# A change to a kernel

A Trainium2 kernel in raw Bass. Each change is traced through the code before it is run; then its result is given, and at the end why.

## The inputs

From the reference program:

~~~python
kernel_name = 'mk_seq_postln_d2_jaxref_r4_7f6b8a'
~~~

The reference program's inputs, by name, type and shape:

~~~text
L0_attn_x: float32 [2, 1024, 512]
L0_attn_wq: float32 [512, 512]
L0_attn_wk: float32 [512, 512]
L0_attn_wv: float32 [512, 512]
L0_attn_wo: float32 [512, 512]
L0_attn_lambda_q1: float32 [16]
L0_attn_lambda_k1: float32 [16]
L0_attn_lambda_q2: float32 [16]
L0_attn_lambda_k2: float32 [16]
L0_attn_subln_w: float32 [32]
L0_ffn_gate_w: int32 [2048, 512]
L0_ffn_gate_scale: float32 [2048]
L0_ffn_up_w: int32 [2048, 512]
L0_ffn_up_scale: float32 [2048]
L0_ffn_down_w: int32 [512, 2048]
L0_ffn_down_scale: float32 [512]
L1_attn_Wq: float32 [512, 512]
L1_attn_Wk: float32 [128, 512]
L1_attn_Wv: float32 [128, 512]
L1_attn_Wo: float32 [512, 512]
L1_attn_lambda_q1: float32 [16]
L1_attn_lambda_k1: float32 [16]
L1_attn_lambda_q2: float32 [16]
L1_attn_lambda_k2: float32 [16]
L1_attn_ln_w: float32 [32]
L1_ffn_weight: float32 [512, 512]
L1_ffn_scale_weight: float32 [512]
L1_ffn_bias: float32 [512]
~~~

## The kernel

This version passes the check below. Parts that the changes do not touch are left out, as marked.

~~~python
import math
from contextlib import ExitStack
import concourse.bass as bass
from concourse import mybir
F32 = mybir.dt.float32
BF16 = mybir.dt.bfloat16
I32 = mybir.dt.int32
ALU = mybir.AluOpType
ACT = mybir.ActivationFunctionType
AX = mybir.AxisListType
ds = bass.ds
P = 128
B, T, D = 2, 1024, 512
TOK = B * T
KD = D // P
CH = 512
NCH = TOK // CH
NT = TOK // P
HD = 16
VD = 2 * HD
NH = D // VD
KV_HEADS = 4
PARTS = 3
FFN = 2048
FT = FFN // P
Q_PART = [0, 0, 0, 1, 1, 2]
K_PART = [0, 1, 2, 0, 1, 0]
SROWS = len(Q_PART) * HD
FROWS = SROWS + 2
KT = T // P
QC = T // CH
QPC = CH // P
HEADS = B * NH
FFN_W = 2 * KD * FFN + FT * D
FFN_SLICE = 4096
EPS = 1e-5
LAMBDA_INIT = 0.8 - 0.6 * math.exp(-0.3 * 12)
MASKED = -1e30
# ... lines 39 to 44 stand in the diff
        self.name, self.k_dims, self.v_dims, self.causal = name, k_dims, v_dims, causal
        self.k_subs = k_dims // HD // NH if k_dims == D else 1
        self.steps = [(qc, kt, max(0, kt - QPC * qc) * P if causal else 0)
                      for qc in range(QC) for kt in range(QPC * (qc + 1) if causal else KT)]
        self.units = []
        for sub in range(2):
            for qt in range(KT):
                keys = (qt + 1) * P if causal else T
                for kc in range(-(-keys // CH)):
# ... lines 54 to 91 stand in the diff
    def k_stack(self, n):
        return n if self.k_subs == 2 else n // 2
L0 = Layer("l0", D, D, False)
L1 = Layer("l1", D // 4, D // 4, True)
def qkv_phase(nc, L, xT_d, w_d, q_stack_d, k_stack_d, v_sb):
    names = ["wq", "wk", "wv"]
    widths = [D, L.k_dims, L.v_dims]
    q_tiles, k_tiles = D // P, L.k_dims // P
    MT = q_tiles + k_tiles
    with ExitStack() as ctx:
        sb = lambda n, s, d: ctx.enter_context(nc.sbuf_tensor(f"{L.name}_{n}", s, d))
        ps = lambda n, s, d: ctx.enter_context(nc.psum_tensor(f"{L.name}_{n}", s, d))
        sem = lambda n: ctx.enter_context(nc.semaphore(f"{L.name}_{n}"))
        w = [sb(f"{n}_sb", [P, KD, x], F32) for n, x in zip(names, widths)]
        xc = sb("xc", [P, 2, KD, CH], F32)
        part = [[sb(f"part{r}{i}", [P, CH], BF16) for i in range(PARTS)] for r in range(2)]
        rest = [sb(f"rest{r}", [P, CH], F32) for r in range(2)]
        p_qk = ps("p_qk", [P, 2, CH], F32)
        p_v = ps("p_v", [P, 2, CH], F32)
# ... lines 111 to 114 left out
        block = ctx.enter_context(nc.Block())
        @block.sync
        def _(sp):
            with sp.Fori(0, NCH // 2, 1) as j:
                for par in range(2):
                    for m in range(MT):
# ... lines 121 to 123 left out
                        bat, tin = j, par * CH
                        sp.wait_ge(part3, (j * 2 + par) * MT + m + 1)
                        for g in range(len(Q_PART)):
                            i = (Q_PART if is_q else K_PART)[g]
                            subs = P // HD
                            mm = m if is_q else m - q_tiles
                            per_batch = (D if is_q else L.k_dims) // HD
                            out = dst[ds(bat * per_batch + mm * subs, subs), g * HD:(g + 1) * HD, tin:tin + CH]
# ... lines 132 to 134 left out
        @block.gpsimd
        def _(pool):
            for t, d in zip(w, w_d):
                pool.dma_start(t[:, :, :], d.rearrange("(k p) n -> p k n", p=P)).then_inc(w_in, 16)
            def load(c, par):
                pool.dma_start(xc[:, par, :, :], xT_d.rearrange("(k p) n -> p k n", p=P)[:, :, ds(c * CH, CH)]
                               ).then_inc(x_in[par], 16)
            for par in range(2):
                load(par, par)
            with pool.Fori(0, NCH // 2 - 1, 1) as j:
                for par in range(2):
                    pool.wait_ge(v_done, (2 * j + par + 1) * QPC)
                    load(2 * j + 2 + par, par)
        @block.tensor
        def _(pe):
            pe.wait_ge(w_in, 16 * len(w))
            with pe.Fori(0, NCH // 2, 1) as j:
                for par in range(2):
                    pe.wait_ge(x_in[par], 16 * j + 16)
                    for m in range(MT):
# ... lines 155 to 157 left out
                        for k in range(KD):
                            last = pe.matmul(p_qk[:, u % 2, :], wt[:, k, mm * P:(mm + 1) * P], xc[:, par, k, :],
                                             start=k == 0, stop=k == KD - 1)
                        last.then_inc(qk_done, 1)
                    for t in range(QPC):
                        u = par * QPC + t
                        pe.wait_ge(v_kept, j * (2 * QPC) + max(u - 1, 0))
                        for k in range(KD):
                            last = pe.matmul(p_v[:, u % 2, 0:L.v_dims], xc[:, par, k, t * P:(t + 1) * P],
                                             w[2][:, k, :], start=k == 0, stop=k == KD - 1)
                        last.then_inc(v_done, 1)
        @block.scalar
        def _(act):
            with act.Fori(0, NCH // 2, 1) as j:
                for u in range(2 * MT):
                    n = j * (2 * MT) + u
                    r = u % 2
                    act.wait_ge(qk_done, n + 1)
                    act.wait_ge(stored[r], 16 * len(Q_PART) * (j * MT + u // 2))
                    act.activation(part[r][0][:, :], p_qk[:, r, :], ACT.Copy).then_inc(part1, 1)
                    act.wait_ge(rest1, n + 1)
                    act.activation(part[r][1][:, :], rest[r][:, :], ACT.Copy).then_inc(part2, 1)
                    if u % MT == MT - 1:
                        for t in range(QPC):
                            k = (u // MT) * QPC + t
                            act.wait_ge(v_done, j * (2 * QPC) + k + 1)
                            act.activation(v_sb[:, ds((j * (2 * QPC) + k) * L.v_dims, L.v_dims)],
                                           p_v[:, k % 2, 0:L.v_dims], ACT.Copy).then_inc(v_kept, 1)
        @block.vector
        def _(dve):
            with dve.Fori(0, NCH // 2, 1) as j:
                for u in range(2 * MT):
                    n = j * (2 * MT) + u
                    r = u % 2
                    dve.wait_ge(part1, n + 1)
                    dve.wait_ge(part3, j * (2 * MT) + max(u - 1, 0))
                    dve.tensor_tensor(rest[r][:, :], p_qk[:, r, :], part[r][0][:, :], ALU.subtract).then_inc(rest1, 1)
# ... lines 195 to 200 stand in the diff
    with ExitStack() as ctx:
        sb = lambda n, s, d: ctx.enter_context(nc.sbuf_tensor(f"{L.name}_{n}", s, d))
        ps = lambda n, s, d: ctx.enter_context(nc.psum_tensor(f"{L.name}_{n}", s, d))
        sem = lambda n: ctx.enter_context(nc.semaphore(f"{L.name}_{n}"))
        q = [sb(f"q{i}", [P, 2, T], BF16) for i in range(2)]
        k = [sb(f"k{i}", [P, KS, T], BF16) for i in range(2)]
        v = [sb(f"v{i}", [P, KT, VD], F32) for i in range(2)]
        prob = [sb(f"prob{i}", [P, 2, CH], F32) for i in range(PRING)]
        ones = sb("ones", [P, VD], F32)
        maxima = sb("maxima", [P, 2 * KT, 2], F32)
        shift = sb("shift", [P, 2 * KT], F32)
        shift_parts = sb("shift_parts", [P, 2, 2 * KT], BF16)
        shift_rows = sb("shift_rows", [4 * KT, P], BF16)
        sums = sb("sums", [P, CH], F32)
# ... lines 215 to 235 stand in the diff
                if not first:
                    sp.wait_ge(scored, (n - 1) * S)
                sp.dma_start(q[par][0:SROWS, :, :],
                             q_stack_d[ds(2 * n, 2)].rearrange("s r t -> r s t")).then_inc(q_in[par], 16)
                sp.dma_start(k[par][0:SROWS, :, :],
                             k_stack_d[ds(L.k_stack(n) * KS, KS)].rearrange("s r t -> r s t")
                             ).then_inc(q_in[par], 16)
            def shift_row(n, par):
                sp.wait_ge(shift_copied, n + 1)
                for i in range(2):
                    sp.dma_start(q[par][SROWS + i:SROWS + i + 1, :, :],
                                 shift_rows[2 * KT * i:2 * KT * (i + 1), :]).then_inc(shift_in[par], 16)
            load(0, 0, first=True)
            shift_row(0, 0)
            load(1, 1, first=True)
            shift_row(1, 1)
            with sp.Fori(0, HEADS // 2 - 1, 1) as j:
                for par in range(2):
                    load(2 * j + 2 + par, par)
                    shift_row(2 * j + 2 + par, par)
            for par in range(2):
                sp.wait_ge(shift_in[par], 32 * HEADS // 2)
        @block.gpsimd
        def _(pool):
            def take_v(n, par):
                tiles = v_sb[:, 0:NT * L.v_dims].rearrange("p (t c) -> p t c", c=L.v_dims)
                pool.tensor_copy(v[par][:, :, :], tiles[:, ds((n // NH) * KT, KT), ds(L.v_column(n), VD)]
                                 ).then_inc(v_in, 1)
            if ffn_w is not None:
                for at, src in ffn_src:
                    pool.dma_start(ffn_w[:, at:at + src.shape[1] * src.shape[2]].bitcast(I32), src
                                   ).then_inc(wt_in, 16)
            for par in range(2):
                take_v(par, par)
            with pool.Fori(0, HEADS // 2 - 1, 1) as j:
                for par in range(2):
                    pool.wait_ge(summed, (2 * j + par + 1) * S)
                    take_v(2 * j + 2 + par, par)
            if ffn_w is not None:
# ... lines 275 to 303 stand in the diff
                                     q[par][0:FROWS, sub, qc * CH + off:(qc + 1) * CH], start=True, stop=not diagonal)
                    if diagonal:
                        last = pe.matmul(p_score[:, s % 2, sub, off:off + P], C.ident_b[:, :], C.mask_kq[:, :],
                                         start=False, stop=True)
                last.then_inc(scored, 1)
            def sum_up(n, par, s):
                qc, kt, off = L.steps[s]
                if s == 0:
# ... lines 312 to 378 stand in the diff
            head(HEADS - 2, 0)
# ... lines 380 to 427 stand in the diff
            dve.memset(sums[:, :], 1.0).then_inc(ready, 1)
# ... lines 429 to 442 stand in the diff
        ps = lambda n, s, d: ctx.enter_context(nc.psum_tensor(f"{name}_{n}", s, d))
        sem = lambda n: ctx.enter_context(nc.semaphore(f"{name}_{n}"))
        wo = sb("wo", [P, KD, D], F32)
        wo_in, wo_ready = sem("wo_in"), sem("wo_ready")
        square = sb("square", [P, D], F32)
        mean_sq = sb("mean_sq", [P, NH], F32)
        rms = sb("rms", [P, NH], F32)
        inv_rms = sb("inv_rms", [P, NH], F32)
        normed = [sb(f"normed{i}", [P, D], F32) for i in range(2)]
        normed_T = [sb(f"normed_T{i}", [P, KD, P], F32) for i in range(2)]
        x = [sb(f"x{i}", [P, D], F32) for i in range(2)]
        res = sb("res", [P, D], F32)
        stats = sb("stats", [P, 6], F32)
        mv = sb("mv", [P, 2], F32)
# ... lines 457 to 461 left out
        p_nT = ps("p_nT", [P, 2, KD, P], F32)
        p_o = ps("p_o", [P, 2, D], F32)
        p_yT = ps("p_yT", [P, 2, KD, P], F32)
        x_in = [sem("x_in0"), sem("x_in1")]
        squared, summed, rooted, inverted, scaled = (sem("squared"), sem("summed"), sem("rooted"), sem("inverted"),
                                                     sem("scaled"))
        turned, turned_kept, projected = sem("turned"), sem("turned_kept"), sem("projected")
# ... lines 469 to 472 left out
        block = ctx.enter_context(nc.Block())
        def order(engine, first, second):
# ... lines 475 to 477 left out
            with engine.Fori(0, NT // 2 - 1, 1) as j:
# ... lines 479 to 483 left out
        @block.sync
        def _(sp):
            def load(t, par):
                sp.wait_ge(added, at_least(t, -1))
                sp.dma_start(x[par][:, :], x_d[ds(t * P, P), :]).then_inc(x_in[par], 16)
            def store(t, par):
                sp.wait_ge(y_done, t + 1)
                sp.wait_ge(y_kept, t + 1)
                sp.dma_start(x_out_d[ds(t * P, P), :], y[par][:, :]).then_inc(out[par], 16)
                sp.dma_start(xT_v[:, :, ds(t * P, P)], y_T[par][:, :, :]).then_inc(out[par], 16)
            sp.dma_start(wo[:, :, :], wo_d.rearrange("(k p) n -> p k n", p=P)).then_inc(wo_in, 16)
            order(sp, load, store)
            for par in range(2):
                sp.wait_ge(out[par], 32 * NT // 2)
        @block.gpsimd
        def _(pool):
            pool.wait_ge(wo_in, 16)
            for k in range(KD):
                pool.tensor_scalar(wo[:, k, :], wo[:, k, :], norm_w, 1.0 - LAMBDA_INIT, ALU.mult,
                                   ALU.mult).then_inc(wo_ready, 1)
            if ffn_w is not None:
                for i in range(FFN_W // FFN_SLICE):
                    at = slice(i * FFN_SLICE, (i + 1) * FFN_SLICE)
                    pool.tensor_scalar(ffn_w[:, at], ffn_w[:, at].bitcast(I32), 1.0, -ZERO_POINT, ALU.mult, ALU.add)
        @block.vector
        def _(dve):
            def first(t, par):
                a = attn[:, ds(t * D, D)]
                dve.wait_ge(summed, t)
                dve.tensor_tensor(square[:, :], a, a, ALU.mult).then_inc(squared, 1)
                dve.wait_ge(squared, t + 1)
                dve.wait_ge(rooted, t)
                dve.tensor_reduce(mean_sq[:, :], square[:, :].rearrange("p (h w) -> p h w", w=VD), AX.X,
                                  ALU.add).then_inc(summed, 1)
# ... lines 518 to 521 left out
                dve.wait_ge(turned, at_least(t, -1))
                dve.tensor_tensor(normed[par][:, :].rearrange("p (h w) -> p h w", w=VD),
                                  a.rearrange("p (h w) -> p h w", w=VD),
                                  inv_rms[:, :].unsqueeze(2).to_broadcast([P, NH, VD]), ALU.mult).then_inc(scaled, 1)
            def second(t, par):
# ... lines 527 to 540 left out
                dve.tensor_scalar(y[par][:, :], res[:, :], mv[:, 0:1], rstd[:, 0:1], ALU.subtract,
                                  ALU.mult).then_inc(y_done, 1)
            order(dve, first, second)
        @block.scalar
        def _(act):
            def first(t, par):
                act.wait_ge(summed, t + 1)
                act.wait_ge(inverted, t)
                act.activation(rms[:, :], mean_sq[:, :], ACT.Sqrt, bias=C.eps[:, 0:1], scale=1.0 / VD
                               ).then_inc(rooted, 1)
                act.wait_ge(turned, t + 1)
                act.wait_ge(projected, at_least(t, -1))
                act.activation(normed_T[par][:, :, :], p_nT[:, par, :, :], ACT.Copy).then_inc(turned_kept, 1)
            def second(t, par):
                act.wait_ge(stat2, t + 1)
                act.wait_ge(rstd_done, t)
                act.activation(std[:, :], mv[:, 1:2], ACT.Sqrt, bias=C.eps[:, 0:1]).then_inc(std_done, 1)
                act.wait_ge(y_turned, t + 1)
                act.wait_ge(out[par], 32 * (t // 2))
                act.activation(y_T[par][:, :, :], p_yT[:, par, :, :], ACT.Copy).then_inc(y_kept, 1)
            order(act, first, second)
        @block.tensor
        def _(pe):
            def first(t, par):
                pe.wait_ge(scaled, t + 1)
                pe.wait_ge(turned_kept, at_least(t, -1))
                for i in range(KD):
                    last = pe.transpose(p_nT[:, par, i, :], normed[par][:, i * P:(i + 1) * P], C.ident[:, :])
                last.then_inc(turned, 1)
                pe.wait_ge(turned_kept, t + 1)
                pe.wait_ge(added, at_least(t, -1))
                for i in range(KD):
                    last = pe.matmul(p_o[:, par, :], normed_T[par][:, i, :], wo[:, i, :], start=i == 0,
                                     stop=i == KD - 1)
                last.then_inc(projected, 1)
            def second(t, par):
                pe.wait_ge(y_done, t + 1)
                pe.wait_ge(y_kept, at_least(t, -1))
                for i in range(KD):
                    last = pe.transpose(p_yT[:, par, i, :], y[par][:, i * P:(i + 1) * P], C.ident[:, :])
                last.then_inc(y_turned, 1)
# ... lines 582 to 587 left out
def ffn_phase(nc, wg, wu, wd, h, g_scale, u_scale, d_scale_d, xT_d, x_d, x_out_d, xT_out_d, C):
    name = "ffn"
    with ExitStack() as ctx:
        sb = lambda n, s, d: ctx.enter_context(nc.sbuf_tensor(f"{name}_{n}", s, d))
        ps = lambda n, s, d: ctx.enter_context(nc.psum_tensor(f"{name}_{n}", s, d))
        sem = lambda n: ctx.enter_context(nc.semaphore(f"{name}_{n}"))
        xc = sb("xc", [P, KD, CH], F32)
        h = h.rearrange("p (i n) -> p i n", i=FT)
        d_scale = sb("d_scale", [P, D], F32)
        silu = [sb(f"silu{i}", [P, CH], F32) for i in range(2)]
# ... lines 598 to 606 left out
        p_g = ps("p_g", [P, 2, CH], F32)
        p_u = ps("p_u", [P, 2, CH], F32)
        p_d = ps("p_d", [P, 2, D], F32)
        p_yT = ps("p_yT", [P, 2, KD, P], F32)
        ready, scale_in = sem("ready"), sem("scale_in")
# ... lines 612 to 617 left out
        block = ctx.enter_context(nc.Block())
# ... lines 619 to 622 left out
        def _(sp):
            def store_T(c, base):
                for t in range(QPC):
                    sp.wait_ge(y_kept, base + t + 1)
                    sp.dma_start(xT_ov[:, :, ds(c * CH + t * P, P)], y_T[:, :, :]).then_inc(outT, 16)
            sp.dma_start(d_scale[:, :], d_scale_d.partition_broadcast(P)).then_inc(scale_in, 16)
            with sp.Fori(0, NCH, 1) as c:
                sp.wait_ge(u_done, c * FT)
                sp.dma_start(xc[:, :, :], xT_v[:, :, ds(c * CH, CH)]).then_inc(xT_in, 16)
# ... lines 632 to 640 left out
        def _(pool):
            pool.memset(y[:, :, :], 0.0).then_inc(ready, 1)
        @block.tensor
        def _(pe):
            def turn(base):
                pe.wait_ge(y_done, base)
                for t in range(QPC):
                    pe.wait_ge(y_kept, base if t < 2 else base + t - 1)
                    for i in range(KD):
                        last = pe.transpose(p_yT[:, t % 2, i, :], y[:, t, i * P:(i + 1) * P], C.ident[:, :])
                    last.then_inc(y_turned, 1)
            pe.wait_ge(ready, 1)
            with pe.Fori(0, NCH, 1) as c:
                pe.wait_ge(xT_in, 16 * c + 16)
                for i in range(FT):
                    n = c * FT + i
                    pe.wait_ge(silu_done, c * FT + max(i - 1, 0))
                    for k in range(KD):
                        last = pe.matmul(p_g[:, i % 2, :], wg[:, k, i * P:(i + 1) * P], xc[:, k, :], start=k == 0,
                                         stop=k == KD - 1)
                    last.then_inc(g_done, 1)
                    pe.wait_ge(h_done, c * FT + max(i - 1, 0))
                    for k in range(KD):
                        last = pe.matmul(p_u[:, i % 2, :], wu[:, k, i * P:(i + 1) * P], xc[:, k, :], start=k == 0,
                                         stop=k == KD - 1)
                    last.then_inc(u_done, 1)
                    if i == TURN_AT:
                        turn(c * QPC)
                for t in range(QPC):
                    pe.wait_ge(d_scaled, c * QPC + max(t - 1, 0))
                    for i in range(FT):
                        if t == 0:
                            pe.wait_ge(h_done, c * FT + i + 1)
                        last = pe.matmul(p_d[:, t % 2, :], h[:, i, t * P:(t + 1) * P], wd[:, i, :], start=i == 0,
                                         stop=i == FT - 1)
                    last.then_inc(d_done, 1)
            turn(NCH * QPC)
        @block.scalar
        def _(act):
            def keep_turned(base):
                for t in range(QPC):
                    act.wait_ge(y_turned, base + t + 1)
                    act.wait_ge(outT, 16 * (base + t))
                    act.activation(y_T[:, :, :], p_yT[:, t % 2, :, :], ACT.Copy).then_inc(y_kept, 1)
            with act.Fori(0, NCH, 1) as c:
# ... lines 686 to 695 left out
                act.activation(std[:, :], mv[:, :, 1], ACT.Sqrt, bias=C.eps[:, 0:1]).then_inc(std_done, 1)
            keep_turned(NCH * QPC)
        @block.vector
        def _(dve):
            dve.wait_ge(scale_in, 16)
            with dve.Fori(0, NCH, 1) as c:
                for i in range(FT):
# ... lines 703 to 707 left out
                    dve.scalar_tensor_tensor(out=h[:, i, :], in0=p_u[:, i % 2, :], scalar=u_scale[:, i:i + 1],
                                             in1=silu[i % 2][:, :], op0=ALU.mult, op1=ALU.mult).then_inc(h_done, 1)
                dve.wait_ge(x_in, 16 * c + 16)
                for t in range(QPC):
# ... lines 712 to 714 left out
                    dve.tensor_tensor(down[:, :], p_d[:, t % 2, :], d_scale[:, :], ALU.mult).then_inc(d_scaled, 1)
# ... lines 716 to 730 left out
                for t in range(QPC):
                    dve.tensor_scalar(y[:, t, :], y[:, t, :], mv[:, t, 0:1], rstd[:, t:t + 1], ALU.subtract,
                                      ALU.mult).then_inc(y_done, 1)
def linear_phase(nc, w_d, scale_d, bias_d, xT_d, x_d, out_d, C):
    name = "lin"
    with ExitStack() as ctx:
        sb = lambda n, s, d: ctx.enter_context(nc.sbuf_tensor(f"{name}_{n}", s, d))
        ps = lambda n, s, d: ctx.enter_context(nc.psum_tensor(f"{name}_{n}", s, d))
        sem = lambda n: ctx.enter_context(nc.semaphore(f"{name}_{n}"))
        w = sb("w", [P, KD, D], F32)
        scale_b, bias_b = sb("scale", [P, D], F32), sb("bias", [P, D], F32)
# ... lines 742 to 759 left out
        block = ctx.enter_context(nc.Block())
        xT_v = xT_d.rearrange("(k p) n -> p k n", p=P)
        @block.gpsimd
        def _(pool):
            pool.dma_start(w[:, :, :], w_d.rearrange("(k p) n -> p k n", p=P)).then_inc(w_in, 16)
            with pool.Fori(0, NT // 2, 1) as j:
                for par in range(2):
                    t = 2 * j + par
                    pool.wait_ge(y_done, t)
                    pool.wait_ge(y_done, t + 1)
                    pool.dma_start(out_d[ds(t * P, P), :], y[par][:, :]).then_inc(out[par], 16)
            for par in range(2):
                pool.wait_ge(out[par], 16 * NT // 2)
        @block.sync
        def _(sp):
            sp.dma_start(scale_b[:, :], scale_d.partition_broadcast(P)).then_inc(rows_in, 16)
            sp.dma_start(bias_b[:, :], bias_d.partition_broadcast(P)).then_inc(rows_in, 16)
            with sp.Fori(0, NT // 2, 1) as j:
                for par in range(2):
                    t = 2 * j + par
                    sp.wait_ge(added, 2 * j)
                    sp.dma_start(xT[par][:, :, :], xT_v[:, :, ds(t * P, P)]).then_inc(x_in[par], 16)
                    sp.dma_start(x[par][:, :], x_d[ds(t * P, P), :]).then_inc(x_in[par], 16)
        @block.tensor
        def _(pe):
            pe.wait_ge(w_in, 16)
            with pe.Fori(0, NT // 2, 1) as j:
                for par in range(2):
                    pe.wait_ge(x_in[par], 32 * j + 32)
                    pe.wait_ge(o_scaled, 2 * j)
                    for i in range(KD):
                        last = pe.matmul(p_o[:, par, :], xT[par][:, i, :], w[:, i, :], start=i == 0, stop=i == KD - 1)
                    last.then_inc(o_done, 1)
        @block.scalar
        def _(act):
            with act.Fori(0, NT, 1) as t:
                act.wait_ge(stat2, t + 1)
                act.wait_ge(rstd_done, t)
                act.activation(std[:, :], mv[:, 1:2], ACT.Sqrt, bias=C.eps[:, 0:1]).then_inc(std_done, 1)
        @block.vector
        def _(dve):
            dve.wait_ge(rows_in, 32)
            with dve.Fori(0, NT // 2, 1) as j:
                for par in range(2):
# ... lines 804 to 806 left out
                    dve.tensor_tensor(scaled[:, :], p_o[:, par, :], scale_b[:, :], ALU.mult).then_inc(o_scaled, 1)
# ... lines 808 to 823 left out
                    dve.tensor_scalar(y[par][:, :], res[:, :], mv[:, 0:1], rstd[:, 0:1], ALU.subtract,
                                      ALU.mult).then_inc(y_done, 1)
class Constants:
    pass
def setup_phase(nc, C, lambdas, neg_lambda, norm_ws, norm_w, rows):
    with ExitStack() as ctx:
        sb = lambda n, s, d: ctx.enter_context(nc.sbuf_tensor(f"set_{n}", s, d))
        sem = lambda n: ctx.enter_context(nc.semaphore(f"set_{n}"))
# ... lines 832 to 835 left out
        v_in, w_in, r_in = sem("v_in"), sem("w_in"), sem("r_in")
        blank, c1, c2, c3, c4 = sem("blank"), sem("c1"), sem("c2"), sem("c3"), sem("c4")
        block = ctx.enter_context(nc.Block())
        @block.sync
        def _(sp):
            for l in range(2):
                for e in range(2):
                    for f in range(2):
                        sp.dma_start(vec[:, l, e, f, :], lambdas[l][2 * e + f].partition_broadcast(P)
                                     ).then_inc(v_in, 16)
                for i in range(P // VD):
                    sp.dma_start(norm_w[i * VD:(i + 1) * VD, l:l + 1], norm_ws[l].unsqueeze(1)).then_inc(w_in, 16)
            for dst, src in rows:
                sp.dma_start(dst, src).then_inc(r_in, 16)
            sp.wait_ge(r_in, 16 * len(rows))
            sp.wait_ge(w_in, 16 * 2 * (P // VD))
        @block.gpsimd
        def _(pool):
            for t in (C.ident, C.ident_b, C.mask_qk, C.mask_kq):
                pool.memset(t[:, :], 0.0).then_inc(blank, 1)
            pool.memset(C.eps[:, :], EPS).then_inc(blank, 1)
            pool.wait_ge(blank, 5)
            for t in (C.ident, C.ident_b):
                pool.affine_select(out=t[:, :], in_=t[:, :], compare_op=ALU.not_equal, fill=1.0, base=0,
                                   pattern=[[-1, P]], channel_multiplier=1)
            pool.affine_select(out=C.mask_qk[:, :], in_=C.mask_qk[:, :], compare_op=ALU.is_ge, fill=MASKED, base=0,
                               pattern=[[-1, P]], channel_multiplier=1)
            pool.affine_select(out=C.mask_kq[:, :], in_=C.mask_kq[:, :], compare_op=ALU.is_ge, fill=MASKED, base=0,
                               pattern=[[1, P]], channel_multiplier=-1)
        @block.vector
        def _(dve):
            dve.wait_ge(v_in, 16 * 8)
            dve.tensor_tensor(prod[:, :, :, :], vec[:, :, :, 0, :], vec[:, :, :, 1, :], ALU.mult).then_inc(c1, 1)
            dve.wait_ge(c1, 1)
            dve.tensor_reduce(dots[:, :, :], prod[:, :, :, :], AX.X, ALU.add).then_inc(c2, 1)
            dve.wait_ge(c3, 1)
            for l in range(2):
                dve.scalar_tensor_tensor(out=neg_lambda[l][:, :], in0=lam[:, l, 1:2], scalar=-LAMBDA_INIT,
                                         in1=lam[:, l, 0:1], op0=ALU.add, op1=ALU.subtract)
        @block.scalar
        def _(act):
            act.wait_ge(c2, 1)
            act.activation(lam[:, :, :], dots[:, :, :], ACT.Exp).then_inc(c3, 1)
def program(nc, A, out):
# ... lines 880 to 886 left out
    with ExitStack() as ctx:
        sb = lambda n, s, d: ctx.enter_context(nc.sbuf_tensor(n, s, d))
        C = Constants()
        C.ident = sb("ident", [P, P], F32)
        C.ident_b = sb("ident_b", [P, P], BF16)
        C.mask_qk = sb("mask_qk", [P, P], BF16)
        C.mask_kq = sb("mask_kq", [P, P], BF16)
        C.eps = sb("eps", [P, 1], F32)
# ... lines 895 to 944 left out
~~~

## The check

Each version is built for the chip and then run in the instruction-level simulator with its race detector on. The run must end, and the outputs must be finite and agree with the reference within bounds. A version can fail by a data race, a semaphore race, a deadlock, NaN or inf, wrong values, a read of memory that it has not written, or a refusal by the build. The simulator fills memory that was never written with NaN and refuses most reads of bytes that still belong to an earlier tile. The race detector takes semaphore waits and drains, with what follows from them, as order. Queue order serves between TensorE's matmuls and transposes, except in the row-tile case below; on another engine it does not order a compute instruction's write after an earlier compute instruction's read, whatever the distance. It also counts as data races, when nothing orders them, two engines on one PSUM bank and 32-partition quadrant, reads included; two matmuls from different row tiles of one tiling mode into one bank and quadrant; and two Pool instructions in which different Q7 cores both read or both write the same 16 partitions, the cores being counted from each operand's start partition. A wait on an engine's compute instruction covers its earlier compute instructions. Most reads of SBUF or PSUM bytes last written under another tensor's name are refused, padding included.

## Change 1, to the kernel above

~~~diff
--- before.py
+++ after.py
@@ -39,6 +39,9 @@
 ZERO_POINT = 128.0
 PRING = 4
 FIRST_UNIT, LAST_UNIT, SHIFT_LAG = 0.1, 0.8, 0.06
+TURN_LAG = 1
+RING = 3
+AHEAD = PRING
 UNIT_FIXED = 75
 class Layer:
     def __init__(self, name, k_dims, v_dims, causal):
@@ -54,38 +57,40 @@
                     self.units.append((sub, qt, kc, min(CH, keys - kc * CH)))
         assert len(self.steps) % PRING == 0 and len(self.units) % 2 == 0
         self.qc_last = [max(s for s, x in enumerate(self.steps) if x[0] == qc) for qc in range(QC)]
+        self.ring_first = len(self.units) + 1
+        self.ring_head = len(self.units) + 1 + QC
         self.orders = {has_next: self.order(has_next) for has_next in (False, True)}
     def order(self, has_next):
         S = len(self.steps)
         items = []
-        for s in range(S):
-            width = CH - self.steps[s][2]
-            items.append(("score", s, 2 * width))
-            if s == 1:
+        for s in range(1, S + 1):
+            if s < S or has_next:
+                items.append(("score", s, 2 * (CH - self.steps[s % S][2])))
+            if s == TURN_LAG:
                 items.append(("turn", QC - 1, 0))
-            if s > 0:
-                items.append(("sum", s - 1, 4 * (CH - self.steps[s - 1][2])))
             for qc in range(QC - 1):
-                if s == min(self.qc_last[qc] + 3, S - 1):
+                if s == self.qc_last[qc] + 1 + TURN_LAG:
                     items.append(("turn", qc, 0))
-        items.append(("sum", S - 1, 4 * (CH - self.steps[-1][2])))
+            items.append(("sum", s - 1, 4 * (CH - self.steps[s - 1][2])))
         if not has_next:
             return [x[:2] for x in items]
         work = sum(x[2] for x in items)
         cost = [keys + UNIT_FIXED for _, _, _, keys in self.units]
-        out, done, u, spent = [], 0, 0, 0
+        out, done, u, spent, turned = [], 0, 0, 0, False
         for what, i, weight in items:
+            if (what, i) == ("score", S) and not turned:
+                out.append(("turn_shift", 0))
+                turned = True
             out.append((what, i))
             done += weight
             while u < len(cost) and done >= work * (FIRST_UNIT + (LAST_UNIT - FIRST_UNIT) * spent / sum(cost)):
                 out.append(("max", u))
                 spent += cost[u]
                 u += 1
-            if u == len(cost) and ("turn_shift", 0) not in out and done >= work * (LAST_UNIT + SHIFT_LAG):
+            if u == len(cost) and not turned and done >= work * (LAST_UNIT + SHIFT_LAG):
                 out.append(("turn_shift", 0))
-        assert u == len(cost)
-        if ("turn_shift", 0) not in out:
-            out.append(("turn_shift", 0))
+                turned = True
+        assert u == len(cost) and turned
         return out
     def v_column(self, n):
         return (n % NH) * VD if self.v_dims == D else ((n % NH) // (NH // KV_HEADS)) * VD
@@ -195,6 +200,9 @@
                     dve.wait_ge(part2, n + 1)
                     dve.tensor_tensor(part[r][2][:, :], rest[r][:, :], part[r][1][:, :],
                                       ALU.subtract).then_inc(part3, 1)
+def credit(engine, *semaphores):
+    for semaphore in semaphores:
+        engine.sem_inc(semaphore, AHEAD)
 def attention_phase(nc, L, q_stack_d, k_stack_d, v_sb, attn, neg_lambda, C, ffn_w=None, ffn_src=()):
     S, U = len(L.steps), len(L.units)
     KS = L.k_subs
@@ -215,21 +223,29 @@
         recip = sb("recip", [P, QPC, 2], F32)
         half = sb("half", [P, 2, QPC, VD], F32)
         p_score = ps("p_score", [P, 2, 2, CH], F32)
-        p_max = ps("p_max", [P, 2, CH], F32)
+        p_ring = ps("p_ring", [P, RING, CH], F32)
         p_out = ps("p_out", [P, CH], F32)
-        p_turn = ps("p_turn", [P, QPC, P], F32)
         q_in = [sem("q_in0"), sem("q_in1")]
         shift_in = [sem("shift_in0"), sem("shift_in1")]
         ready = sem("ready")
-        scored, exped, summed = sem("scored"), sem("exped"), sem("summed")
-        max_scored, reduced = sem("max_scored"), sem("reduced")
-        shift_a, shift_b, shift_c = sem("shift_a"), sem("shift_b"), sem("shift_c")
-        shift_turned, shift_copied = sem("shift_turned"), sem("shift_copied")
-        out_copied, out_turned, out_recip, out_scaled, out_kept = (
-            sem("out_copied"), sem("out_turned"), sem("out_recip"), sem("out_scaled"), sem("out_kept"))
-        v_in = sem("v_in")
-        wt_in = sem("wt_in")
+        scored, exped, summed, out_copied = sem("scored"), sem("exped"), sem("summed"), sem("out_copied")
+        filled, freed = sem("filled"), sem("freed")
+        shift_a, shift_b, shift_c, shift_copied = sem("shift_a"), sem("shift_b"), sem("shift_c"), sem("shift_copied")
+        reduced = sem("reduced")
+        out_recip, out_scaled, out_kept = sem("out_recip"), sem("out_scaled"), sem("out_kept")
+        v_in, wt_in = sem("v_in"), sem("wt_in")
         block = ctx.enter_context(nc.Block())
+        def ring_items(n, has_next=True):
+            at = 0
+            for what, i in L.orders[has_next]:
+                if what in ("max", "turn", "turn_shift"):
+                    yield what, i, at
+                    at += 1
+                else:
+                    yield what, i, None
+            assert at == (L.ring_head if has_next else QC)
+        def ring_count(n, at):
+            return at if n is None else L.ring_first + n * L.ring_head + at
         @block.sync
         def _(sp):
             def load(n, par, first=False):
@@ -275,29 +291,31 @@
                 pool.wait_ge(wt_in, 16 * len(ffn_src))
         @block.tensor
         def _(pe):
-            def max_unit(n, par, u):
+            credit(pe, summed)
+            def take_bank(count, at):
+                pe.wait_ge(freed, AHEAD + count - at + max(at - RING + 1, 0))
+            def max_unit(n, par, u, count, at):
                 sub, qt, kc, keys = L.units[u]
+                bank = p_ring[:, at % RING, :]
                 if u == 0:
                     pe.wait_ge(q_in[par], 32 * (n // 2) + 32)
-                if u < 2:
-                    pe.wait_ge(shift_copied, n)
-                pe.wait_ge(reduced, n * U + max(u - 1, 0))
+                take_bank(count, at)
                 diagonal = L.causal and kc == qt // QPC
-                last = pe.matmul(p_max[:, u % 2, 0:keys], q[par][0:SROWS, sub, qt * P:(qt + 1) * P],
+                last = pe.matmul(bank[:, 0:keys], q[par][0:SROWS, sub, qt * P:(qt + 1) * P],
                                  k[par][0:SROWS, sub * (KS - 1), kc * CH:kc * CH + keys], start=True, stop=not diagonal)
                 if diagonal:
-                    last = pe.matmul(p_max[:, u % 2, keys - P:keys], C.ident_b[:, :], C.mask_qk[:, :],
-                                     start=False, stop=True)
-                last.then_inc(max_scored, 1)
-            def turn_shift(n):
+                    last = pe.matmul(bank[:, keys - P:keys], C.ident_b[:, :], C.mask_qk[:, :], start=False, stop=True)
+                last.then_inc(filled, 1)
+            def turn_shift(n, count, at):
                 pe.wait_ge(shift_c, n + 1)
-                pe.transpose(p_max[0:4 * KT, 0, 0:P // 2].bitcast(BF16), shift_parts[:, :, :].rearrange(
-                    "p a b -> p (a b)"), C.ident_b[:, :]).then_inc(shift_turned, 1)
+                take_bank(count, at)
+                pe.transpose(p_ring[0:4 * KT, at % RING, 0:P // 2].bitcast(BF16),
+                             shift_parts[:, :, :].rearrange("p a b -> p (a b)"), C.ident_b[:, :]).then_inc(filled, 1)
             def score(n, par, s):
                 qc, kt, off = L.steps[s]
                 if s == 0:
                     pe.wait_ge(shift_in[par], 32 * (n // 2) + 32)
-                pe.wait_ge(exped, n * S + max(s - 1, 0))
+                pe.wait_ge(exped, AHEAD + n * S + s - 1)
                 for sub in range(2):
                     diagonal = L.causal and kt >= QPC * qc
                     last = pe.matmul(p_score[:, s % 2, sub, off:CH], k[par][0:FROWS, sub * (KS - 1), kt * P:(kt + 1) * P],
@@ -312,67 +330,64 @@
                     pe.wait_ge(v_in, n + 1)
                 first, final = kt == 0, s == L.qc_last[qc]
                 if first:
-                    pe.wait_ge(out_copied, QC * n + qc)
-                pe.wait_ge(exped, n * S + s + 1)
+                    pe.wait_ge(out_copied, AHEAD + QC * n + qc)
+                pe.wait_ge(exped, AHEAD + n * S + s + 1)
                 for sub in range(2):
                     for i, lhs in enumerate((v[par][:, kt, :], ones[:, :])):
                         r0 = (2 * sub + i) * VD
                         last = pe.matmul(p_out[r0:r0 + VD, off:CH], lhs, prob[s % PRING][:, sub, off:CH],
                                          start=first, stop=final)
                 last.then_inc(summed, 1)
-            def turn(count):
-                pe.wait_ge(out_copied, count)
-                pe.wait_ge(out_kept, count)
+            def turn(copied, count, at):
+                pe.wait_ge(out_copied, AHEAD + copied)
+                take_bank(count, at)
                 for i in range(QPC):
-                    last = pe.transpose(p_turn[:, i, :], sums[:, i * P:(i + 1) * P], C.ident[:, :])
-                last.then_inc(out_turned, 1)
+                    last = pe.transpose(p_ring[:, at % RING, i * P:(i + 1) * P], sums[:, i * P:(i + 1) * P],
+                                        C.ident[:, :])
+                last.then_inc(filled, 1)
+            def head(n, par, has_next=True):
+                for what, i, at in ring_items(n, has_next):
+                    if what == "score":
+                        score(*((n, par, i) if i < S else (n + 1, 1 - par, 0)))
+                    elif what == "sum":
+                        sum_up(n, par, i)
+                    elif what == "turn":
+                        turn(QC * n + (0 if i == QC - 1 else i + 1), ring_count(n, at), at)
+                    elif what == "max":
+                        max_unit(n + 1, 1 - par, i, ring_count(n, at), at)
+                    else:
+                        turn_shift(n + 1, ring_count(n, at), at)
+            pe.wait_ge(ready, 5)
+            for u in range(U):
+                max_unit(0, 0, u, u, u)
+            turn_shift(0, U, U)
+            score(0, 0, 0)
+            with pe.Fori(0, HEADS // 2 - 1, 1) as j:
+                for par in range(2):
+                    head(2 * j + par, par)
+            head(HEADS - 2, 0)
+            head(HEADS - 1, 1, has_next=False)
+            turn(QC * HEADS, ring_count(HEADS - 1, QC), QC)
+        @block.scalar
+        def _(act):
+            credit(act, exped, out_copied)
+            def copy_out(n, qc):
+                act.wait_ge(summed, AHEAD + n * S + L.qc_last[qc] + 1)
+                act.wait_ge(out_kept, AHEAD + QC * n + qc + 1)
+                act.activation(sums[:, :], p_out[:, :], ACT.Copy).then_inc(out_copied, 1)
+            def exp(n, i):
+                qc, kt, off = L.steps[i]
+                act.wait_ge(scored, n * S + i + 1)
+                act.wait_ge(summed, AHEAD + n * S + i - PRING + 1)
+                act.activation(prob[i % PRING][:, :, off:CH], p_score[:, i % 2, :, off:CH], ACT.Exp,
+                               scale=HD ** -0.5).then_inc(exped, 1)
             def head(n, par, has_next=True):
                 for what, i in L.orders[has_next]:
                     if what == "score":
-                        score(n, par, i)
-                    elif what == "sum":
-                        sum_up(n, par, i)
-                    elif what == "turn":
-                        turn(QC * n + (0 if i == QC - 1 else i + 1))
-                    elif what == "max":
-                        max_unit(n + 1, 1 - par, i)
-                    else:
-                        turn_shift(n + 1)
-            pe.wait_ge(ready, 5)
-            for u in range(U):
-                max_unit(0, 0, u)
-            turn_shift(0)
-            with pe.Fori(0, HEADS // 2 - 1, 1) as j:
-                for par in range(2):
-                    head(2 * j + par, par)
-            head(HEADS - 2, 0)
-            head(HEADS - 1, 1, has_next=False)
-            turn(QC * HEADS)
-        @block.scalar
-        def _(act):
-            def copy_shift(n, sent=None):
-                act.wait_ge(shift_turned, n + 1)
-                if sent:
-                    act.wait_ge(*sent)
-                act.activation(shift_rows[:, :], p_max[0:4 * KT, 0, 0:P // 2].bitcast(BF16),
-                               ACT.Copy).then_inc(shift_copied, 1)
-            def copy_out(n, qc):
-                act.wait_ge(summed, n * S + L.qc_last[qc] + 1)
-                act.wait_ge(out_turned, QC * n + qc + 1)
-                act.activation(sums[:, :], p_out[:, :], ACT.Copy).then_inc(out_copied, 1)
-            def head(n, par, has_next=True):
-                for what, i in L.orders[has_next]:
-                    if what == "score":
-                        qc, kt, off = L.steps[i]
-                        act.wait_ge(scored, n * S + i + 1)
-                        act.wait_ge(summed, n * S + max(i - PRING + 1, 0))
-                        act.activation(prob[i % PRING][:, :, off:CH], p_score[:, i % 2, :, off:CH], ACT.Exp,
-                                       scale=HD ** -0.5).then_inc(exped, 1)
+                        exp(*((n, i) if i < S else (n + 1, 0)))
                     elif what == "sum" and i in L.qc_last:
                         copy_out(n, L.qc_last.index(i))
-                    elif what == "turn_shift":
-                        copy_shift(n + 1, (shift_in[par], 32 * (n // 2) + 32))
-            copy_shift(0)
+            exp(0, 0)
             with act.Fori(0, HEADS // 2 - 1, 1) as j:
                 for par in range(2):
                     head(2 * j + par, par)
@@ -380,48 +395,57 @@
             head(HEADS - 1, 1, has_next=False)
         @block.vector
         def _(dve):
-            def reduce(n, u):
+            credit(dve, freed, out_kept)
+            def reduce(u, count, at):
                 sub, qt, kc, keys = L.units[u]
-                dve.wait_ge(max_scored, n * U + u + 1)
-                if u == 0:
-                    dve.wait_ge(shift_a, n)
-                dve.tensor_reduce(maxima[:, sub * KT + qt, kc:kc + 1], p_max[:, u % 2, 0:keys], AX.X, ALU.max,
-                                  negate=True).then_inc(reduced, 1)
-            def make_shift(n):
-                dve.wait_ge(reduced, (n + 1) * U)
+                dve.wait_ge(filled, count + 1)
+                dve.tensor_reduce(maxima[:, sub * KT + qt, kc:kc + 1], p_ring[:, at % RING, 0:keys], AX.X, ALU.max,
+                                  negate=True).then_inc(freed, 1)
+            def make_shift(n, count):
+                dve.wait_ge(freed, AHEAD + count + 1)
                 dve.tensor_reduce(shift[:, :], maxima[:, :, :], AX.X, ALU.min).then_inc(shift_a, 1)
                 dve.wait_ge(shift_a, n + 1)
-                dve.wait_ge(shift_turned, n)
                 dve.tensor_copy(shift_parts[:, 0, :], shift[:, :]).then_inc(shift_b, 1)
                 dve.wait_ge(shift_b, n + 1)
                 dve.tensor_tensor(shift_parts[:, 1, :], shift[:, :], shift_parts[:, 0, :],
                                   ALU.subtract).then_inc(shift_c, 1)
-            def keep(count, n, qc):
-                dve.wait_ge(out_turned, count + 1)
-                cols = p_turn[:, :, :].rearrange("p b (s w) -> p b s w", s=2)
-                dve.wait_ge(out_kept, count)
+            def copy_shift(n, count, at, sent=None):
+                dve.wait_ge(filled, count + 1)
+                if sent:
+                    dve.wait_ge(*sent)
+                dve.tensor_copy(shift_rows[:, :], p_ring[0:4 * KT, at % RING, 0:P // 2].bitcast(BF16)
+                                ).then_inc(shift_copied, 1)
+                dve.wait_ge(shift_copied, n + 1)
+                dve.sem_inc(freed, 1)
+            def keep(kept, n, qc, count, at):
+                dve.wait_ge(filled, count + 1)
+                cols = p_ring[:, at % RING, :].rearrange("p (b s w) -> p b s w", b=QPC, s=2)
+                dve.wait_ge(out_kept, AHEAD + kept)
                 dve.reciprocal(recip[:, :, :], cols[:, :, :, VD]).then_inc(out_recip, 1)
-                dve.wait_ge(out_recip, count + 1)
-                for sub in range(2):
-                    dve.tensor_tensor(half[:, sub, :, :], cols[:, :, sub, 0:VD],
-                                      recip[:, :, sub:sub + 1].to_broadcast([P, QPC, VD]),
-                                      ALU.mult).then_inc(out_scaled, 1)
-                dve.wait_ge(out_scaled, 2 * count + 2)
+                dve.wait_ge(out_recip, kept + 1)
+                dve.tensor_tensor(half[:, 0, :, :], cols[:, :, 0, 0:VD], recip[:, :, 0:1].to_broadcast([P, QPC, VD]),
+                                  ALU.mult).then_inc(out_scaled, 1)
+                dve.tensor_tensor(half[:, 1, :, :], cols[:, :, 1, 0:VD], recip[:, :, 1:2].to_broadcast([P, QPC, VD]),
+                                  ALU.mult).then_inc(freed, 1)
+                dve.wait_ge(out_scaled, kept + 1)
+                dve.wait_ge(freed, AHEAD + count + 1)
                 tiles = attn[:, :].rearrange("p (t c) -> p t c", c=D)
                 to = tiles[:, ds((n // NH) * KT + qc * QPC, QPC), ds((n % NH) * VD, VD)]
                 dve.scalar_tensor_tensor(
                     out=to, in0=half[:, 1, :, :], scalar=neg_lambda, in1=half[:, 0, :, :],
                     op0=ALU.mult, op1=ALU.add).then_inc(out_kept, 1)
             def head(n, par, has_next=True):
-                for what, i in L.orders[has_next]:
+                for what, i, at in ring_items(n, has_next):
                     if what == "max":
-                        reduce(n + 1, i)
+                        reduce(i, ring_count(n, at), at)
                         if i == U - 1:
-                            make_shift(n + 1)
+                            make_shift(n + 1, ring_count(n, at))
+                    elif what == "turn_shift":
+                        copy_shift(n + 1, ring_count(n, at), at, (shift_in[par], 32 * (n // 2) + 32))
                     elif what == "turn" and i == QC - 1:
-                        keep(QC * n, (n + (HEADS - 1)) % HEADS, i)
+                        keep(QC * n, (n + (HEADS - 1)) % HEADS, i, ring_count(n, at), at)
                     elif what == "turn":
-                        keep(QC * n + i + 1, n, i)
+                        keep(QC * n + i + 1, n, i, ring_count(n, at), at)
             dve.memset(ones[:, :], 1.0).then_inc(ready, 1)
             for i in range(2):
                 dve.memset(k[i][SROWS:FROWS, :, :], 1.0).then_inc(ready, 1)
@@ -429,14 +453,15 @@
             dve.memset(maxima[:, :, :], 3e38).then_inc(ready, 1)
             dve.wait_ge(ready, 5)
             for u in range(U):
-                reduce(0, u)
-            make_shift(0)
+                reduce(u, u, u)
+            make_shift(0, U - 1)
+            copy_shift(0, U, U)
             with dve.Fori(0, HEADS // 2 - 1, 1) as j:
                 for par in range(2):
                     head(2 * j + par, par)
             head(HEADS - 2, 0)
             head(HEADS - 1, 1, has_next=False)
-            keep(QC * HEADS, HEADS - 1, QC - 1)
+            keep(QC * HEADS, HEADS - 1, QC - 1, ring_count(HEADS - 1, QC), QC)
 def mix_phase(nc, name, attn, wo_d, norm_w, x_d, x_out_d, xT_out_d, C, ffn_w=None):
     with ExitStack() as ctx:
         sb = lambda n, s, d: ctx.enter_context(nc.sbuf_tensor(f"{name}_{n}", s, d))
~~~

### Trace

1. The diff, in order.
 - Constants: `TURN_LAG = 1`, `RING = 3`, `AHEAD = PRING` (4).
 - `Layer`: adds `ring_first`, `ring_head`. `order` now runs s from 1 to S, emits the next head's first score as item S, puts turns before sums, and emits `turn_shift` no later than item S.
 - `credit`: `sem_inc(semaphore, AHEAD)`.
 - PSUM: `p_max` and `p_turn` become `p_ring` [P, 3, CH]. `filled`, `freed` replace `max_scored`, `shift_turned` and `out_turned`, and `freed` takes over from `reduced`.
 - PE: credits `summed`; `take_bank`; waits on `exped` and `out_copied` gain AHEAD.
 - ACT: credits `exped`, `out_copied`; loses the shift copy; `copy_out` waits `out_kept`.
 - DVE: credits `freed`, `out_kept`; gains `copy_shift`; `keep` and `reduce` use the ring.
 - The sync body and the Pool body (`load`, `shift_row`, `take_v`) are not altered.

2. Sizes. L0: S = 16, U = 2·8·2 = 32, `ring_first` 33, `ring_head` 35. L1: S = 4+8 = 12, U = 24, 25 and 27. PSUM: `p_score` 4 banks, `p_ring` 3, `p_out` 1, which is 8 of 8. It fits, and four 128-column fp32 transposes fill one ring bank exactly.

3. Does the ring index clash at a head's edge? `at` restarts at 0, while L0's last items, 33 and 34, sit in banks 0 and 1. `take_bank` waits `AHEAD + count - at + max(at - RING + 1, 0)`: for at = 0, 1, 2 that is AHEAD + the head's base, so every earlier item is freed. For at = 3 it is base + 1, so item 0 of that bank is freed; at = 34 asks base + 32, so item 31 (bank 1) is freed. Each ring item gives one `freed`: `reduce`, `copy_shift` (by `sem_inc`), and the second product in `keep`. The counts agree.

4. Can `sem_inc(freed, 1)` in `copy_shift` run before the copy ends? `dve.wait_ge(shift_copied, n + 1)` stands directly before it, and a wait on the engine's instruction covers the earlier ones, so the increment is in order with the engine's `freed` updates.

5. PE and ACT credits. `score` waits `exped` ≥ 4 + nS + s − 1: s = 0, n = 0 asks 3 (credit is 4); s = 2 asks 5, the first exp, whose buffer 0 is reused. `score(n+1, 0)` asks 4 + (n+1)S − 1, so exp S−2 is done, and S is even, so the buffer matches. `exp` waits `summed` ≥ 4 + nS + i − 3: i = 4 asks 5, one real sum, and `prob[0]` was last read by sum 0. These balance.

6. Does the early score hang? It needs `shift_in` for head n+1. `turn_shift` is forced out before item S, `copy_shift` on DVE then feeds `shift_row(n+1)`. SP reached that after `load(n+1)`, which asked `scored` ≥ nS, already met. ACT's `exp(n+1, 0)` precedes `copy_out(n, 1)`, and PE issues score S before sum S−1, so nothing is circular.

7. `sums` and `p_out`. `copy_out(0, 0)` waits `out_kept` ≥ 5, which the keep of the turn at s = 1 gives; that turn reads the memset ones. For qc 0 of L0 the turn comes at s = 9, after sum 7 at s = 8; it asks `out_copied` ≥ 4 + 2n + 1, and sum 8 asks the same. Closed.

8. DVE's dropped waits. `reduce` no longer waits `shift_a`, but `make_shift` itself waits `shift_a` before going on, so `maxima` is read before it is rewritten. `shift_parts` no longer waits `shift_turned`; `copy_shift(n)` waits `filled` past that transpose before `make_shift(n+1)` begins. `half` and `recip` are rewritten only after `out_kept` ≥ AHEAD + kept. `shift_rows` is rewritten only after `shift_in` of the previous head. These hold. The bf16 copy reads PSUM and writes SBUF, which the Trainium skill allows for VectorE at element alignment.

9. Who else waits on a credited semaphore? `freed`, `exped`, `out_copied`, `out_kept`: no one outside PE, ACT and DVE. `scored` is uncredited, so SP's `sp.wait_ge(scored, (n - 1) * S)` still means what it says. `summed`, however, has a third reader, on Pool: `pool.wait_ge(summed, (2 * j + par + 1) * S)` followed by `take_v(2 * j + 2 + par, par)`. That line carries no AHEAD.

10. By hand in L0, j = 0, par = 0: the wait asks 16. `credit(pe, summed)` has put in 4, so 16 is reached after 12 real sums, steps 0 to 11. Pool then runs `pool.tensor_copy(v[par][:, :, :], ...)` on all of `v[0]`. Head 0's sums 12 to 15 are qc 1, kt 4 to 7, and read `v[par][:, kt, :]` from `v[0]` as the stationary operand.

11. Does anything else hold Pool back? Before the loop it issues the `ffn_w` DMAs (where present) and two `take_v` copies; inside the loop `summed` is its only wait, and `wt_in` is waited on after it. PE's `pe.wait_ge(v_in, n + 1)` orders the copy before head 2's sums, not after head 0's. So the write of `v[0]` and four reads by TensorE are unordered. In a middle trip, n = 5, Pool asks 96 and gets it at 92 real sums, with the last four open; the last trip, n = 29, is the same, and L1 has steps 8 to 11 exposed in each head. The engines run independently, as the Trainium skill's overview says, with only semaphores between them.

12. Weighing. The unadjusted `summed` wait is a write-after-read hole on every trip of the Pool loop, independent of timing for a detector that works from semaphore order. Finite wrong values could follow if Pool overtakes PE, but the unordered pair is met first. The ring, the other credits and the early score closed. The forecast is a data race on `v[0]` between Pool's copy for head 2 and head 0's last four sums.

Verdict before the run: it fails with a data race (chance of passing: 3 in 100).

### Result

The version failed with a data race.

~~~text
RaceCondition: Single-core race (core 0)
WRITE(l0_v0) without proper synchronization with prior op READ(l0_v0) which is PE instruction #343, but this WRITE is only synchronized with PE instructions through #335.
Prior Instruction I-1534 :  PE Matmult out=[dt.float32@l0_p_out_set+32768:[[512, 32], [1, 512]]] in=[dt.float32@l0_prob0_set+512:[[1024, 128], [1, 512]], dt.float32@l0_v0_set+128:[[256, 128], [1, 32]]] start_tensor_calc=False stop_tensor_calc=False tile_size=(128, 32) tile_position=(0, 64) 
Current Instruction I-1119 :  PL TensorCopy out=[dt.float32@l0_v0_set:[[256, 128], [1, 256]]] in=[dt.float32@v_all_set:R[Pool_tmp_1136][[8192, 128], [512, 8], [1, 32]]]  update:S[l0_v_in]++1
~~~

## Trying a fix

Steps 9 to 11 found it. In the message, offset 128 in `l0_v0` is kt 4 and `l0_prob0` fits s = 12, the first sum left uncovered; `l0_v_in` marks `take_v`. The credit on `summed` set it off. Pool's wait is the only unshifted `summed` wait, so it needs AHEAD.

~~~diff
--- before.py
+++ after.py
@@ -286,5 +286,5 @@
             with pool.Fori(0, HEADS // 2 - 1, 1) as j:
                 for par in range(2):
-                    pool.wait_ge(summed, (2 * j + par + 1) * S)
+                    pool.wait_ge(summed, AHEAD + (2 * j + par + 1) * S)
                     take_v(2 * j + 2 + par, par)
             if ffn_w is not None:
~~~

For j = 0, par = 0 in L0 the wait becomes 20, reached only after sixteen real sums, so every read of `v[0]` by head 0 precedes the copy; L1 gets the same shift. PE needs `v_in` for head 2 only after those sums and head 1's, so no cycle appears. Space is unchanged. The remaining risk is a fault behind this one in the ring or in the moved increment of `freed`, whose counts close by hand. Chance of passing: 88 in 100.

The patched version passed the check.

The run confirms the repair under the check; the patched version was not run on a chip. The patch cures the fault and adds no more order than needed: Pool again waits for every sum that reads `v[par]`. It keeps the ring and the early score, and gives up only the premature copy into `v[par]`. The attention phase's other two waits on `summed`, both in ACT, already carry AHEAD, and the `summed` of `mix_phase` is another semaphore, so no further place needs mending.

## Why change 1 failed

A wait for at least a count proves only what is left once the credit is taken off. This follows from how semaphores count: `sem_inc` by AHEAD and a finished sum raise the same value. Before the change `summed` started at 0, so the same Pool line stood for all the sums of a head.

A chip is exposed too: the Trainium skill's architecture page says engines run in parallel and synchronise only through semaphores, so head 0's last sums could take head 2's values (not run).

The trace in hindsight. The forecast was right. Steps 9 and 10 decided it, and both hold.
Step 11 miscounts: "four reads by TensorE are unordered". Each of the four sums reads `v[par][:, kt, :]` once per `sub`, so eight matmuls read `v[0]`. The step also says that layer 1 is exposed "in each head". Steps 8 to 11 are the right ones for S = 12, but only in heads 0 to 29, since no copy follows into the buffers of heads 30 and 31. The other recounted numbers hold: 96 met at 92 real sums for n = 5, and n = 29 last.
The patched version differs from the failing one only in the Pool wait, so the check found no fault in the ring, the early score and the remaining credits that steps 3 to 8 closed.

To carry over. When a change starts a semaphore with a credit, list every wait on it in every engine's block, unchanged blocks included, and recount what each threshold now proves.
